# Reordering the global step schedule of a macaron block kernel, with matching changes to the hidden-slot map, logits storage, weight-split placement and Pool's bias work

A Trainium2 kernel in raw Bass, reviewed for correctness before it was run.

## The reference

~~~python
import numpy as np
import jax
import jax.numpy as jnp
def _softmax(x, axis=-1):
    return jax.nn.softmax(x, axis=axis)
def _gelu(x):
    return jax.nn.gelu(x, approximate=True)
def _silu(x):
    return jax.nn.silu(x)
def _sigmoid(x):
    return jax.nn.sigmoid(x)
def _layernorm(x, axis=-1, eps=1e-05):
    m = jnp.mean(x, axis=axis, keepdims=True)
    v = jnp.var(x, axis=axis, keepdims=True)
    return (x - m) / jnp.sqrt(v + eps)
def _scatter_add(tgt, idx, src, axis=0):
    return tgt.at[idx].add(src)
def _segment_sum(src, seg, n):
    return jax.ops.segment_sum(src, seg, n)
kernel_name = 'mk_macaron_d1_jaxref_r8_ca77e4'
def setup_inputs(seed: int=0):
    np.random.seed(seed)
    _w = jnp.asarray
    def _L0_attn_setup():
        import jax, jax.numpy as jnp
        import numpy as np
        import math
        B, S, D = (4, 256, 256)
        QK = D // 8
        EXP = D * 2
        RESIDUAL_DEPTH = 144
        NUM_BLOCKS = 24
        key = jax.random.key(seed)
        k_x, k_e, k_p = jax.random.split(key, 3)
        x = jax.random.normal(k_x, (B, S, D), jnp.float32)
        expand_scale = 0.5 / math.sqrt(RESIDUAL_DEPTH) / 2.0
        project_scale = 1.0 / math.sqrt(RESIDUAL_DEPTH) / 2.0 / NUM_BLOCKS
        expand = expand_scale * jax.random.normal(k_e, (2 * QK + 2 * EXP, D), jnp.float32)
        project = project_scale * jax.random.normal(k_p, (D, EXP), jnp.float32)
        return {'x': x, 'ln_gamma': jnp.ones((D,), jnp.float32), 'ln_beta': jnp.zeros((D,), jnp.float32), 'expand': expand, 'project': project, 'pos_mult': jnp.float32(1.0)}
    _L0_attn_in = _L0_attn_setup()
    def _L0_ffn_setup():
        import jax, jax.numpy as jnp
        import numpy as np
        B, S, D, H = (4, 256, 256, 1024)
        def fwht(x):
            orig_shape = x.shape
            n = orig_shape[-1]
            x = x.reshape(-1, n)
            h = 1
            while h < n:
                xb = x.reshape(-1, n // (2 * h), 2, h)
                a = xb[:, :, 0, :]
                b = xb[:, :, 1, :]
                x = jnp.stack([a + b, a - b], axis=2).reshape(-1, n)
                h *= 2
            scale = jnp.asarray(1.0 / np.sqrt(n), dtype=x.dtype)
            return (x * scale).reshape(orig_shape)
        key = jax.random.key(seed)
        kx, k1, k2, k3 = jax.random.split(key, 4)
        x = jax.random.normal(kx, (B, S, D), dtype=jnp.float32)
        W1 = jax.random.normal(k1, (H, D), dtype=jnp.float32) * (1.0 / np.sqrt(D))
        W2 = jax.random.normal(k2, (D, H), dtype=jnp.float32) * (1.0 / np.sqrt(H))
        W3 = jax.random.normal(k3, (H, D), dtype=jnp.float32) * (1.0 / np.sqrt(D))
        return {'x': x, 'W1': W1, 'W2': W2, 'W3': W3}
    _L0_ffn_in = _L0_ffn_setup()
    _d = {'L0_attn_x': _L0_attn_in['x'], 'L0_attn_ln_gamma': _L0_attn_in['ln_gamma'], 'L0_attn_ln_beta': _L0_attn_in['ln_beta'], 'L0_attn_expand': _L0_attn_in['expand'], 'L0_attn_project': _L0_attn_in['project'], 'L0_attn_pos_mult': _L0_attn_in['pos_mult'], 'L0_ffn_W1': _L0_ffn_in['W1'], 'L0_ffn_W2': _L0_ffn_in['W2'], 'L0_ffn_W3': _L0_ffn_in['W3']}
    _x0 = _d['L0_attn_x']
    _d['L0_attn_x'] = jax.random.normal(jax.random.fold_in(jax.random.key(seed), 1), (2, 512, 256), dtype=_x0.dtype)
    del _x0
    return _d
def reference(L0_attn_x, L0_attn_ln_gamma, L0_attn_ln_beta, L0_attn_expand, L0_attn_project, L0_attn_pos_mult, L0_ffn_W1, L0_ffn_W2, L0_ffn_W3):
    def _L0_attn_ref(x, ln_gamma, ln_beta, expand, project, pos_mult):
        import jax, jax.numpy as jnp
        import numpy as np
        import math
        B, S, D = (4, 256, 256)
        QK = D // 8
        EXP = D * 2
        RESIDUAL_DEPTH = 144
        NUM_BLOCKS = 24
        Bx, Sx, Dx = x.shape
        qk_dim = Dx // 8
        expand_dim = Dx * 2
        v_dim = Dx
        idx = jnp.arange(Sx)
        rel = (idx[None, :] - idx[:, None]).astype(x.dtype)
        causal = idx[None, :] <= idx[:, None]
        attn_mask = jnp.where(causal, jax.nn.softplus(pos_mult) * rel, -jnp.inf)
        mu = x.mean(-1, keepdims=True)
        var = x.var(-1, keepdims=True)
        h = (x - mu) * jax.lax.rsqrt(var + 1e-05) * ln_gamma + ln_beta
        fused = jnp.einsum('bsd,ed->bse', h, expand)
        query = fused[..., :qk_dim]
        key_ = fused[..., qk_dim:2 * qk_dim]
        linear = fused[..., 2 * qk_dim:2 * qk_dim + expand_dim]
        pre_gelu = fused[..., 2 * qk_dim + expand_dim:]
        geglu = linear * jax.nn.gelu(pre_gelu, approximate=False)
        geglu_local = geglu[..., :expand_dim - v_dim]
        value = geglu[..., expand_dim - v_dim:]
        scale = 1.0 / math.sqrt(qk_dim)
        scores = jnp.einsum('bqd,bkd->bqk', query, key_) * scale + attn_mask
        attn = jnp.einsum('bqk,bkd->bqd', jax.nn.softmax(scores, axis=-1), value)
        out = jnp.einsum('bse,de->bsd', jnp.concatenate([geglu_local, attn], axis=-1), project)
        return x + out
    def _L0_ffn_ref(x, W1, W2, W3):
        import jax, jax.numpy as jnp
        import numpy as np
        B, S, D, H = (4, 256, 256, 1024)
        def fwht(x):
            orig_shape = x.shape
            n = orig_shape[-1]
            x = x.reshape(-1, n)
            h = 1
            while h < n:
                xb = x.reshape(-1, n // (2 * h), 2, h)
                a = xb[:, :, 0, :]
                b = xb[:, :, 1, :]
                x = jnp.stack([a + b, a - b], axis=2).reshape(-1, n)
                h *= 2
            scale = jnp.asarray(1.0 / np.sqrt(n), dtype=x.dtype)
            return (x * scale).reshape(orig_shape)
        up_gate = jnp.einsum('bsd,hd->bsh', x, W1)
        up_lin = jnp.einsum('bsd,hd->bsh', x, W3)
        hidden = jax.nn.silu(up_gate) * up_lin
        hidden = fwht(hidden)
        out = jnp.einsum('bsh,dh->bsd', hidden, W2)
        return out
    x = L0_attn_x
    x = x + 0.5 * _L0_ffn_ref(_layernorm(x, axis=-1), L0_ffn_W1, L0_ffn_W2, L0_ffn_W3)
    x = x + _L0_attn_ref(_layernorm(x, axis=-1), L0_attn_ln_gamma, L0_attn_ln_beta, L0_attn_expand, L0_attn_project, L0_attn_pos_mult)
    x = x + 0.5 * _L0_ffn_ref(_layernorm(x, axis=-1), L0_ffn_W1, L0_ffn_W2, L0_ffn_W3)
    return x
_drawn_inputs = setup_inputs
def setup_inputs(seed=0):
    import zlib
    import numpy as np
    out = dict(_drawn_inputs(seed))
    spreads = {'L0_attn_ln_gamma': (1.0, 0.6), 'L0_attn_ln_beta': (0.0, 0.8)}
    factors = {'L0_attn_expand': 8.0, 'L0_attn_project': 8.0}
    for name, (base, spread) in spreads.items():
        noise = np.random.default_rng([zlib.crc32(name.encode()), seed]).standard_normal(out[name].shape)
        drawn = base * np.exp(spread * noise) if base else spread * noise
        out[name] = jnp.asarray(drawn.astype(out[name].dtype))
    for name, factor in factors.items():
        out[name] = (out[name] * factor).astype(out[name].dtype)
    return out
~~~

## The kernel before

This version passed the check below.

Parts that the change does not touch are left out, as marked.

~~~python
from contextlib import ExitStack
import concourse.bass as bass
from concourse import mybir
P = 128
B, S, D, H = 2, 512, 256, 1024
QK, EXP = D // 8, 2 * D
NT = S // P
KD = D // P
NC = H // P
EPS = 1e-5
SCALE = float(QK) ** -0.5
MASKED = 3.0e38
HIDDEN_SLOTS = NC + 1
GATE_BUFS = 3
WARM_UP = 8
COL_Q, COL_K, COL_LOC, COL_VAL = 0, P, 2 * P, 2 * P + 4 * P
EXPAND_COLS = COL_VAL + 2 * D
SPLIT = 512
N_EXPAND_SPLITS = KD * EXPAND_COLS // SPLIT
N_PROJ_SPLITS = (EXP // P) * D // SPLIT
F32 = mybir.dt.float32
F32R = mybir.dt.float32r
ALU = mybir.AluOpType
ACT = mybir.ActivationFunctionType
def tiles(kind, n, b, count=NT):
    return [(kind, n, b, i) for i in range(count)]
def alternate(*lists):
    return [r[n] for n in range(max(map(len, lists))) for r in lists if n < len(r)]
def steps():
    order = tiles("t", 0, 0)
    for f in range(2):
        up = [tiles("up", f, b, NC) for b in range(B)]
        if f == 0:
            order += up[0][:4] + alternate(up[0][4:], tiles("t", 0, 1)) + tiles("had", 0, 0)
        else:
            order += up[0][:1] + tiles("out", 0, 1) + up[0][1:4] + alternate(up[0][4:], tiles("t", 2, 1))
        order += up[1][:1] + tiles("down", f, 0) + up[1][1:]
        if f == 1:
            order += tiles("down", f, 1)
            continue
        order += alternate(tiles("t", 1, 0), tiles("down", 0, 1))
        order += [("q", 0, 0, 0), ("k", 0, 0, 0)] + tiles("loc", 0, 0, KD) + tiles("score", 0, 0)
        order += alternate(tiles("val", 0, 0), tiles("t", 1, 1))
        order += [("q", 0, 1, 0), ("k", 0, 1, 0)] + tiles("loc", 0, 1, KD)
        order += tiles("val", 0, 1)[:2] + alternate(tiles("pt", 0, 0), tiles("val", 0, 1)[2:])
        order += tiles("score", 0, 1) + tiles("av", 0, 0, KD)
        out, pt = tiles("out", 0, 0), tiles("pt", 0, 1)
        order += out[:2] + pt[:1] + out[2:3] + pt[1:2] + out[3:] + pt[2:]
        order += tiles("av", 0, 1, KD) + tiles("t", 2, 0)
    return order
STEPS = steps()
W2S_SPLITS_AFTER = {("up", 0, 0, 6): (0, 1), ("up", 0, 0, 7): (2, 3)}
ATT_SPLITS_AFTER = {("up", 0, 1, 1): (0,), ("up", 0, 1, 3): (1,), ("up", 0, 1, 5): (2,), ("up", 0, 1, 7): (3,),
                    ("down", 0, 1, 0): (4,), ("down", 0, 1, 1): (5,), ("down", 0, 1, 2): (6,)}
def deferred(s, following):
    if s[0] in ("up", "loc", "val"):
        return following[0] in ("up", "loc", "val") or following[:2] == ("t", 1)
    return s[:2] == ("t", 1) and (following[0] == "val" or following[:2] == ("t", 1))
def numbered(kinds):
    return {s: n for n, s in enumerate(s for s in STEPS if s[0] in kinds)}
GATES = numbered({"up", "loc", "val"})
NORMED = numbered({"t"})
ACCS = numbered({"t", "q", "k", "had", "down", "score", "pt", "out"})
SUMS = numbered({"down", "out"})
SOFT = numbered({"pt"})
# ... lines 66 to 75 left out
RING = ring_places()
def banks_of(s):
    return 2 if s[0] in ("up", "loc") else 1
def ring_end(s):
    return RING[s] + banks_of(s)
def occupants(s):
    if s in ACCS:
        return [r for r in ACCS if ACCS[r] == ACCS[s] - 4]
    first = RING[s] - 4
    return [r for r in RING if RING[r] < first + banks_of(s) and ring_end(r) > max(first, 0)] if first + banks_of(s) > 0 else []
def gate_slot(s):
    _, _, b, c = s
    return c if b == 0 else (NC if c == 0 else c - 1)
STATS = [("ffn0", 0), ("ffn0", 1), ("attention", 0), ("attention", 1), ("ffn1", 0), ("ffn1", 1)]
def stat(kind, b):
    return STATS.index((kind, b))
def build_macaron(nc, x_d, w13_d, w2_d, expand_d, proj_d, const_d, gb_d, pos_d, out_d):
    with ExitStack() as ctx:
        def sb(name, shape, dt=F32):
            return ctx.enter_context(nc.sbuf_tensor(name, shape, dt))
        def sem(name):
            return ctx.enter_context(nc.semaphore(name))
        X = sb("residual", [P, B, NT, D])
        w13_raw = sb("w13_raw", [P, 4, 2 * KD * P])
        logits = w13_raw
        with nc.sbuf_tensor("w2_raw", [P, 2, NC * D], F32) as w2_raw:
            pass
        PT = sb("probs_T", [P, 2, NT, S], F32R)
        att_raw = w2_raw[:, :, :].rearrange("p a n -> p (a n)")
        W13 = sb("w13_split", [P, NC, 2, 2 * KD * P], F32R)
        W2 = sb("w2_split", [P, NC, 2, D], F32R)
        w2s = sb("w2_prod_split", [P, 2, NC * D], F32R)
        V = w2s[:, :, :].rearrange("p h (b t d) -> p b t h d", b=B, t=NT)
        WE = sb("expand_split", [P, 2, KD * EXPAND_COLS], F32R)
        WP = sb("proj_split", [P, EXP // P, 2, D], F32R)
        XT = sb("normed_T", [P, B, 2, KD, S], F32R)
        HID = sb("hidden_T", [P, HIDDEN_SLOTS, 2, S], F32R)
        QKS = sb("qk_rows", [P, 2, S], F32R)
# ... lines 114 to 121 left out
        HADR = sb("hadamard", [P, P], F32R)
        gb = sb("gamma_beta", [P, 2 * KD])
        warm = sb("warm", [P, S], mybir.dt.bfloat16)
        NS = len(STATS)
# ... lines 126 to 133 left out
        ring = ctx.enter_context(nc.psum_tensor("ring", [P, 4, 512], F32))
        acc = ctx.enter_context(nc.psum_tensor("acc", [P, 4, 512], F32))
# ... lines 136 to 148 left out
        affine_ready, xt_hi, xt_lo = sem("affine_ready"), sem("xt_hi"), sem("xt_lo")
        x_done = sem("x_done")
        qk_hi, qk_rows = sem("qk_hi"), sem("qk_rows_ready")
        logits_ready, exp_ready, recip_ready, probs_ready = sem("logits_ready"), sem("exp_ready"), sem("recip_ready"), sem("probs_ready")
        pt_hi, pt_lo, av_hi, av_lo = sem("pt_hi"), sem("pt_lo"), sem("av_hi"), sem("av_lo")
        bias_ready, rel_ready, half_ready = sem("bias_ready"), sem("rel_ready"), sem("half_ready")
        warm_ready, table_ready = sem("warm_ready"), sem("table_ready")
        warm_done = sem("warm_done")
        pos_abs, pos_exp, pos_ln, pos_slope = sem("pos_abs"), sem("pos_exp"), sem("pos_ln"), sem("pos_slope")
        def ring_bank(s, n=0):
            return ring[:, (RING[s] + n) % 4]
        def acc_bank(s):
            return acc[:, ACCS[s] % 4]
        def filled(s):
            return (ring_full, ring_end(s)) if s in RING else (acc_full, ACCS[s] + 1)
        def gate_dst(s, part):
            kind, _, b, i = s
            if kind == "up":
                return HID[:, gate_slot(s), part, :]
            if kind == "loc":
                return HID[:, 4 * b + i, part, :]
            return V[:, b, i, part, :]
        def gate_width(s):
            return D if s[0] == "val" else S
        def gate_dst_free(eng, s):
            kind, f, b, i = s
            if kind == "up" and b == 1 and i > 0:
                eng.wait_ge(*filled(("down", f, 0, NT - 1)))
            elif kind == "up" and f == 1:
                eng.wait_ge(*filled(("out", 0, 1 if (b, i) >= (0, 4) else 0, NT - 1)))
            elif kind in ("loc",):
                eng.wait_ge(*filled(("down", 0, 1, NT - 1)))
            elif kind == "val":
                eng.wait_ge(*filled(("had", 0, 0, 3)))
        def xt_free(eng, s):
            _, n, b, _ = s
            if n:
                last = ("up", 0, b, NC - 1) if n == 1 else ("val", 0, b, NT - 1)
                eng.wait_ge(*filled(last))
        def released_by(s):
            kind, f, b, i = s
# ... lines 190 to 206 left out
        def _(sp):
            def load_x(b, t):
                sp.dma_start(X[:, b, t], x_d[b, t * P:(t + 1) * P, :]).then_inc(x_in[b][t], 16)
            def load_w13(c):
                if c >= 4:
                    sp.wait_ge(w13_split, c - 3)
                sp.dma_start(w13_raw[:, c % 4], w13_d[c]).then_inc(w13_in[c], 16)
            for t in (0, 2):
                load_x(0, t)
# ... lines 216 to 225 left out
            sp.dma_start(att_raw[:, 0:KD * EXPAND_COLS], expand_d).then_inc(expand_in, 16)
            sp.dma_start(att_raw[:, KD * EXPAND_COLS:KD * EXPAND_COLS + EXP // P * D], proj_d).then_inc(proj_in, 16)
            for b in range(B):
                for t in range(NT):
# ... lines 230 to 233 left out
        def _(pool):
            nc.gpsimd.memset(minus_half[:], -0.5).then_inc(half_ready, 1)
            nc.gpsimd.memset(warm[:], 0.0).then_inc(warm_ready, 1)
            nc.gpsimd.iota(bias[:], pattern=[[-1, S]], base=S - P, channel_multiplier=1,
                           allow_small_or_imprecise_dtypes=True).then_inc(rel_ready, 1)
            pool.wait_ge(half_ready, 1)
            def columns(kind, b):
                return slice(stat(kind, b) * NT, (stat(kind, b) + 1) * NT)
            def reciprocal_roots(kind, b):
                c = columns(kind, b)
                pool.wait_ge(var_ready, stat(kind, b) + 1)
                nc.gpsimd.tensor_tensor(rstd[:, c], ve[:, c], minus_half[:], ALU.pow).then_inc(rstd_ready, 1)
            def inner_norm_scale(b):
                c, n = columns("attention", b), 5 * b
                var, var_eps, root, scale = (inner[:, b, m] for m in range(4))
                pool.wait_ge(rstd_ready, stat("attention", b) + 1)
                nc.gpsimd.tensor_tensor(var, mv[:, c, 1], rstd[:, c], ALU.mult).then_inc(inner_step, 1)
                pool.wait_ge(inner_step, n + 1)
                nc.gpsimd.tensor_tensor(var, var, rstd[:, c], ALU.mult).then_inc(inner_step, 1)
                pool.wait_ge(inner_step, n + 2)
                nc.gpsimd.tensor_scalar(var_eps, var, EPS, None, ALU.add).then_inc(inner_step, 1)
                pool.wait_ge(inner_step, n + 3)
                nc.gpsimd.tensor_tensor(root, var_eps, minus_half[:], ALU.pow).then_inc(inner_step, 1)
                pool.wait_ge(inner_step, n + 4)
                nc.gpsimd.tensor_tensor(scale, root, rstd[:, c], ALU.mult).then_inc(inner_step, 1)
            def add_outer(b):
                for t in range(NT):
                    n, c = NT * b + t, stat("attention", b) * NT + t
                    if n >= 2:
                        pool.wait_ge(outer_added, n - 1)
                    nc.gpsimd.tensor_scalar(outer[:, t % 2], X[:, b, t], mv[:, c, 0:1], rstd[:, c:c + 1],
                                            ALU.subtract, ALU.mult).then_inc(outer_ready, 1)
                    pool.wait_ge(outer_ready, n + 1)
                    pool.wait_ge(normed_ready, NORMED[("t", 1, b, t)] + 1)
                    nc.gpsimd.tensor_tensor(X[:, b, t], X[:, b, t], outer[:, t % 2], ALU.add).then_inc(outer_added, 1)
            reciprocal_roots("ffn0", 0)
            pool.wait_ge(w2_in, 16)
            for stage in range(3):
                h = 1 << stage
                src = w2_raw[:, stage % 2].rearrange("p (g two r) -> p g two r", two=2, r=h * D)
                dst = w2_raw[:, 1 - stage % 2].rearrange("p (g two r) -> p g two r", two=2, r=h * D)
                if stage:
                    pool.wait_ge(w2_mixed, 2 * stage)
                nc.gpsimd.tensor_tensor(dst[:, :, 0], src[:, :, 0], src[:, :, 1], ALU.add).then_inc(w2_mixed, 1)
                nc.gpsimd.tensor_tensor(dst[:, :, 1], src[:, :, 0], src[:, :, 1], ALU.subtract).then_inc(w2_mixed, 1)
                if stage == 1:
                    reciprocal_roots("ffn0", 1)
            for b in range(B):
                reciprocal_roots("attention", b)
                inner_norm_scale(b)
                add_outer(b)
                if b == 0:
                    pool.wait_ge(rel_ready, 1)
                    pool.wait_ge(pos_slope, 3)
                    nc.gpsimd.tensor_scalar(bias[:], bias[:], pos[:, 5:6], None, ALU.mult).then_inc(rel_ready, 1)
                    pool.wait_ge(rel_ready, 2)
                    nc.gpsimd.affine_select(out=bias[:], in_=bias[:], compare_op=ALU.is_ge, fill=MASKED,
                                            base=S - P, pattern=[[-1, S]], channel_multiplier=1)\
                        .then_inc(bias_ready, 1)
            reciprocal_roots("ffn1", 0)
            reciprocal_roots("ffn1", 1)
        @block.scalar
        def _(act):
            for t in (1, 3):
                act.dma_start(X[:, 0, t], x_d[0, t * P:(t + 1) * P, :]).then_inc(x_in[0][t], 16)
            act.dma_start(const[:], const_d).then_inc(const_in, 16)
            act.dma_start(gb[:], gb_d).then_inc(gb_in, 16)
            act.dma_start(pos[:, 0:1], pos_d.to_broadcast([P, 1])).then_inc(pos_in, 16)
            def split_w13(c):
                act.wait_ge(w13_in[c], 16)
                nc.scalar.activation(W13[:, c, 0], w13_raw[:, c % 4], ACT.Copy).then_inc(w13_hi, 1)
            def split_w2s(n):
                if n == 0:
                    act.wait_ge(w2_mixed, 6)
                r = slice(n * SPLIT, (n + 1) * SPLIT)
                nc.scalar.activation(w2s[:, 0, r], w2_raw[:, 1, r], ACT.Copy).then_inc(w2s_hi, 1)
            def split_att(n):
                act.wait_ge(expand_in if n < N_EXPAND_SPLITS else proj_in, 16)
                src = att_raw[:, n * SPLIT:(n + 1) * SPLIT]
                if n < N_EXPAND_SPLITS:
                    dst = WE[:, 0, n * SPLIT:(n + 1) * SPLIT]
                else:
                    m = n - N_EXPAND_SPLITS
                    dst = WP[:, 2 * m:2 * m + 2, 0, :]
                    src = src.rearrange("p (e d) -> p e d", d=D)
                nc.scalar.activation(dst, src, ACT.Copy).then_inc(att_hi, 1)
            def gate_activation(s):
                n, w = GATES[s], gate_width(s)
# ... lines 322 to 324 left out
                nc.scalar.activation(gated[:, n % GATE_BUFS, 0:w], ring_bank(s)[:, 0:w],
                                     ACT.Silu if s[0] == "up" else ACT.Gelu).then_inc(act_ready, 1)
            def gate_high(s):
                n = GATES[s]
# ... lines 329 to 332 left out
            def position_slope():
                act.wait_ge(pos_abs, 2)
                nc.scalar.activation(pos[:, 2:3], pos[:, 1:2], ACT.Exp, scale=-1.0).then_inc(pos_exp, 1)
                act.wait_ge(pos_exp, 1)
                nc.scalar.activation(pos[:, 3:4], pos[:, 2:3], ACT.Ln, bias=1.0).then_inc(pos_ln, 1)
            def exponentials(b):
                for i in range(NT):
                    n = NT * b + i
                    act.wait_ge(logits_ready, n + 1)
                    row = logits[:, i, 0:(i + 1) * P]
                    nc.scalar.activation(row, row, ACT.Exp, scale=-1.0, bias=soft[:, n, 0:1],
                                         accum_out=soft[:, n, 1:2]).then_inc(exp_ready, 1)
            def transposed_high(s):
                _, f, b, i = s
                xt_free(act, s)
                if f == 1:
                    a = NT * b + i
                    act.wait_ge(affine_ready, KD * (a + 1))
                    src = hfull[:, a % 2]
                else:
                    act.wait_ge(*filled(s))
                    src = acc_bank(s)[:, 0:D]
                nc.scalar.activation(XT[:, b, 0, :, i * P:(i + 1) * P], src.rearrange("p (k m) -> p k m", k=KD),
                                     ACT.Copy).then_inc(xt_hi, 1)
            act.wait_ge(half_ready, 1)
            nc.scalar.activation(pos[:, 5:6], minus_half[:, 0:1], ACT.Silu).then_inc(table_ready, 1)
            split_w13(0)
            pending = None
            for s in STEPS:
# ... lines 362 to 374 left out
                if s == ("up", 0, 0, 2):
                    nc.scalar.activation(HADR[:], had, ACT.Copy).then_inc(had_ready, 1)
                for n in W2S_SPLITS_AFTER.get(s, ()):
                    split_w2s(n)
# ... lines 379 to 382 left out
                if kind == "had":
                    act.wait_ge(*filled(s))
                    nc.scalar.activation(W2[:, 2 * i:2 * i + 2, 0, :],
                                         acc_bank(s).rearrange("p (c d) -> p c d", d=D), ACT.Copy).then_inc(w2_hi, 1)
                if kind in ("q", "k"):
                    act.wait_ge(*filled(s))
                    if b:
                        act.wait_ge(*filled(("score", 0, 0, NT - 1)))
                    which = 0 if kind == "q" else 1
                    nc.scalar.activation(QKS[:, which], acc_bank(s), ACT.Copy,
                                         scale=-1.0 if kind == "q" else 1.0).then_inc(qk_hi, 1)
                if kind == "pt":
                    act.wait_ge(*filled(s))
                    if b:
                        act.wait_ge(*filled(("av", 0, 0, KD - 1)))
                    nc.scalar.activation(PT[:, 0, 0:i + 1, i * P:(i + 1) * P],
                                         acc_bank(s)[:, 0:(i + 1) * P].rearrange("p (j q) -> p j q", q=P),
                                         ACT.Copy).then_inc(pt_hi, 1)
                if kind == "av":
                    act.wait_ge(*filled(s))
                    nc.scalar.activation(HID[:, NT * b + KD + i, 0, :], ring_bank(s), ACT.Copy).then_inc(av_hi, 1)
                if s == ("down", 0, 1, 0):
                    position_slope()
                if s == ("loc", 0, 1, KD - 1):
                    gate_high(s)
                    pending = None
                if s in (("loc", 0, 1, KD - 1), ("score", 0, 1, NT - 1)):
                    exponentials(0 if kind == "loc" else 1)
        @block.vector
        def _(dve):
            def split_w13(c):
                dve.wait_ge(w13_hi, c + 1)
                nc.vector.tensor_tensor(W13[:, c, 1], w13_raw[:, c % 4], W13[:, c, 0].bitcast(F32),
                                        ALU.subtract).then_inc(w13_split, 1)
            def split_w2s(n):
                dve.wait_ge(w2s_hi, n + 1)
                r = slice(n * SPLIT, (n + 1) * SPLIT)
                nc.vector.tensor_tensor(w2s[:, 1, r], w2_raw[:, 1, r], w2s[:, 0, r].bitcast(F32),
                                        ALU.subtract).then_inc(w2s_split, 1)
            def split_att(n):
# ... lines 423 to 426 left out
                else:
                    m = n - N_EXPAND_SPLITS
                    hi, lo = (WP[:, 2 * m:2 * m + 2, h, :] for h in range(2))
                    src = src.rearrange("p (e d) -> p e d", d=D)
                nc.vector.tensor_tensor(lo, src, hi.bitcast(F32), ALU.subtract).then_inc(att_split, 1)
            def statistics(kind, b):
                first = stat(kind, b) * NT
                for t in range(NT):
                    if kind == "ffn0":
                        dve.wait_ge(x_in[b][t], 16)
                    nc.vector.bn_stats(bn[:, first + t], X[:, b, t]).then_inc(bn_done, 1)
                for t in range(NT):
                    dve.wait_ge(bn_done, first + t + 1)
                    nc.vector.bn_aggr(mv[:, first + t], bn[:, first + t]).then_inc(mv_done, 1)
                dve.wait_ge(mv_done, first + NT)
                nc.vector.tensor_scalar(ve[:, first:first + NT], mv[:, first:first + NT, 1], EPS, None, ALU.add)\
# ... lines 443 to 450 left out
            def normed_free(s):
                n = NORMED[s]
                if n >= NT:
                    before = next(r for r in NORMED if NORMED[r] == n - NT)
                    dve.wait_ge(*filled(before))
            def ffn_statistics(f, b):
                if f:
# ... lines 458 to 463 left out
            def attention_statistics(b):
                dve.wait_ge(x_done, SUMS[("down", 0, b, NT - 1)] + 1)
                statistics("attention", b)
            def attention_normalize(b):
# ... lines 468 to 470 left out
            def position_magnitude():
                dve.wait_ge(pos_in, 16)
                nc.vector.tensor_scalar(pos[:, 4:5], pos[:, 0:1], -1.0, None, ALU.mult).then_inc(pos_abs, 1)
                dve.wait_ge(pos_abs, 1)
                nc.vector.tensor_tensor(pos[:, 1:2], pos[:, 0:1], pos[:, 4:5], ALU.max).then_inc(pos_abs, 1)
            def position_slope():
                dve.wait_ge(pos_ln, 1)
                nc.vector.tensor_scalar(pos[:, 4:5], pos[:, 0:1], 0.0, None, ALU.max).then_inc(pos_slope, 1)
                dve.wait_ge(pos_slope, 1)
                nc.vector.tensor_tensor(pos[:, 5:6], pos[:, 4:5], pos[:, 3:4], ALU.add).then_inc(pos_slope, 1)
                dve.wait_ge(pos_slope, 2)
                nc.vector.tensor_scalar(pos[:, 5:6], pos[:, 5:6], 1.0 / SCALE, None, ALU.mult).then_inc(pos_slope, 1)
            def gate(s):
                n, w = GATES[s], gate_width(s)
                linear = ring_bank(s)[:, D:2 * D] if s[0] == "val" else ring_bank(s, 1)
                tile = gated[:, n % GATE_BUFS, 0:w]
                dve.wait_ge(act_ready, n + 1)
                dve.wait_ge(*filled(s))
                nc.vector.tensor_tensor(tile, tile, linear, ALU.mult).then_inc(gate_ready, 1)
            def gate_low(s):
                n = GATES[s]
# ... lines 492 to 495 left out
            def affine(s):
                _, _, b, i = s
                n, a = NORMED[s], NT * b + i
                dve.wait_ge(*filled(s))
                if a >= 2:
                    dve.wait_ge(xt_lo, n - 1)
                for k in range(KD):
                    c = slice(k * P, (k + 1) * P)
                    nc.vector.tensor_scalar(hfull[:, a % 2, c], acc_bank(s)[:, c], gb[:, k:k + 1],
                                            gb[:, KD + k:KD + k + 1], ALU.mult, ALU.add).then_inc(affine_ready, 1)
            def transposed_low(s):
                _, f, b, i = s
# ... lines 508 to 517 left out
            def qk_low(s):
# ... lines 519 to 521 left out
                dve.wait_ge(qk_hi, n + 1)
                nc.vector.scalar_tensor_tensor(part, part.bitcast(F32), mask, acc_bank(s), ALU.mult,
                                               ALU.subtract if kind == "q" else ALU.add).then_inc(qk_rows, 1)
            def negated_logits(s):
                _, _, b, i = s
                w = (i + 1) * P
                dve.wait_ge(*filled(s))
                if b == 0 and i == 0:
                    dve.wait_ge(bias_ready, 1)
                    dve.wait_ge(w13_split, NC)
                if b:
                    dve.wait_ge(*filled(("pt", 0, 0, i)))
                nc.vector.tensor_tensor_reduce(out=logits[:, i, 0:w], in0=acc_bank(s)[:, 0:w],
                                               in1=bias[:, S - w:S], scale=SCALE, scalar=MASKED, op0=ALU.add,
                                               op1=ALU.min, accum_out=soft[:, NT * b + i, 0:1]).then_inc(logits_ready, 1)
            def probabilities(b, i):
                n = NT * b + i
                row = logits[:, i, 0:(i + 1) * P]
                dve.wait_ge(exp_ready, n + 1)
                nc.vector.reciprocal(soft[:, n, 2:3], soft[:, n, 1:2]).then_inc(recip_ready, 1)
                dve.wait_ge(recip_ready, n + 1)
                nc.vector.tensor_scalar(row, row, soft[:, n, 2:3], None, ALU.mult).then_inc(probs_ready, 1)
            def add_product(s):
                kind, _, b, t = s
                dve.wait_ge(*filled(s))
                if kind == "out":
                    dve.wait_ge(outer_added, NT * b + t + 1)
                nc.vector.tensor_tensor(X[:, b, t], X[:, b, t], acc_bank(s)[:, 0:D], ALU.add).then_inc(x_done, 1)
            ffn_statistics(0, 0)
            ffn_normalize(0, 0)
            def low_part(s):
                (transposed_low if s[0] == "t" else gate_low)(s)
            pending = None
            for s in STEPS:
# ... lines 556 to 565 left out
                if pending:
                    low_part(pending)
                pending = s if kind in ("up", "loc", "val") or (kind, f) == ("t", 1) else None
                if s == ("t", 0, 0, 0):
                    split_w13(0)
                if (kind, f, b) == ("up", 0, 0) and i + 2 < NC:
                    split_w13(i + 2)
                if s == ("up", 0, 0, 1):
                    ffn_statistics(0, 1)
                if s == ("up", 0, 0, 2):
                    position_magnitude()
                if s == ("up", 0, 0, 4):
                    ffn_normalize(0, 1)
                for n in W2S_SPLITS_AFTER.get(s, ()):
                    split_w2s(n)
                if kind == "t" and f != 1:
                    transposed_low(s)
                    if s == ("t", 0, 0, NT - 1):
                        split_w13(1)
                if kind == "had":
                    dve.wait_ge(w2_hi, i + 1)
# ... lines 587 to 595 left out
                if kind == "score":
                    negated_logits(s)
                if kind == "pt":
                    dve.wait_ge(pt_hi, SOFT[s] + 1)
                    high, low = (PT[:, h, 0:i + 1, i * P:(i + 1) * P] for h in range(2))
                    nc.vector.tensor_tensor(low, acc_bank(s)[:, 0:(i + 1) * P].rearrange("p (j q) -> p j q", q=P),
                                            high.bitcast(F32), ALU.subtract).then_inc(pt_lo, 1)
                if kind == "av":
                    dve.wait_ge(av_hi, KD * b + i + 1)
                    high, low = (HID[:, NT * b + KD + i, h, :] for h in range(2))
                    nc.vector.tensor_tensor(low, ring_bank(s), high.bitcast(F32), ALU.subtract).then_inc(av_lo, 1)
                if s == ("down", 0, 0, NT - 1):
                    attention_statistics(0)
                if s == ("up", 0, 1, 2):
                    attention_normalize(0)
                if s == ("down", 0, 1, 1):
                    position_slope()
                if s == ("down", 0, 1, NT - 1):
                    attention_statistics(1)
                if s == ("loc", 0, 0, 0):
                    attention_normalize(1)
                if s == ("av", 0, 0, KD - 1):
                    for t in range(NT):
                        probabilities(1, t)
                if s == ("out", 0, 0, NT - 1):
                    ffn_statistics(1, 0)
                if s == ("av", 0, 1, 0):
                    ffn_normalize(1, 0)
                if s == ("out", 0, 1, NT - 1):
                    ffn_statistics(1, 1)
                if s == ("up", 1, 0, 2):
                    ffn_normalize(1, 1)
                if s == ("loc", 0, 1, KD - 1):
                    low_part(s)
                    pending = None
                    for t in range(NT):
                        probabilities(0, t)
        @block.tensor
        def _(pe):
            def mm(out, stationary, moving, start, stop):
                return nc.tensor.matmul(out, stationary, moving, start=start, stop=stop)
            def three(out, stationary, moving, start, stop):
                mm(out, stationary(0), moving(0), start, False)
                mm(out, stationary(0), moving(1), False, False)
# ... lines 640 to 644 left out
            for _ in range(WARM_UP):
                ins = mm(ring[:, 3], warm[:, 0:P], warm[:], True, True)
            ins.then_inc(warm_done, 1)
            pe.wait_ge(warm_done, 1)
            for s in STEPS:
                kind, f, b, i = s
                bank_free(s)
                if kind == "t":
# ... lines 653 to 655 left out
                    for k in range(KD):
                        c = slice(k * P, (k + 1) * P)
                        ins = nc.tensor.transpose(acc_bank(s)[:, c], normed[:, i, c], ident)
                    ins.then_inc(acc_full, 1)
                if kind == "up":
                    pe.wait_ge(xt_lo, NORMED[("t", 2 * f, b, NT - 1)] + 1)
                    pe.wait_ge(w13_split, i + 1)
                    for w in range(2):
                        for k in range(KD):
                            c = slice((w * KD + k) * P, (w * KD + k + 1) * P)
                            ins = three(ring_bank(s, w), lambda h: W13[:, i, h, c], lambda h: XT[:, b, h, k],
                                        k == 0, k == KD - 1)
                        ins.then_inc(ring_full, 1)
                if kind == "had":
                    pe.wait_ge(had_ready, 1)
                    pe.wait_ge(w2s_split, i + 1)
                    r = slice(i * SPLIT, (i + 1) * SPLIT)
                    mm(acc_bank(s), HADR[:], w2s[:, 0, r], True, False)
                    mm(acc_bank(s), HADR[:], w2s[:, 1, r], False, True).then_inc(acc_full, 1)
                if kind == "down":
                    t = slice(i * P, (i + 1) * P)
                    for c in range(NC):
# ... lines 678 to 682 left out
                        ins = three(acc_bank(s)[:, 0:D], lambda h: HID[:, slot, h, t], lambda h: W2[:, c, h],
                                    c == 0, c == NC - 1)
                    ins.then_inc(acc_full, 1)
                if kind in ("q", "k", "loc", "val"):
                    pe.wait_ge(xt_lo, NORMED[("t", 1, b, NT - 1)] + 1)
                    pe.wait_ge(att_split, N_EXPAND_SPLITS)
                if kind in ("q", "k"):
                    at = COL_Q if kind == "q" else COL_K
                    for k in range(KD):
                        c = slice(k * EXPAND_COLS + at, k * EXPAND_COLS + at + P)
                        ins = three(acc_bank(s), lambda h: WE[:, h, c], lambda h: XT[:, b, h, k], k == 0, k == KD - 1)
                    ins.then_inc(acc_full, 1)
                if kind == "loc":
                    for w in range(2):
                        for k in range(KD):
                            at = k * EXPAND_COLS + COL_LOC + (2 * i + w) * P
                            c = slice(at, at + P)
                            ins = three(ring_bank(s, w), lambda h: WE[:, h, c], lambda h: XT[:, b, h, k],
                                        k == 0, k == KD - 1)
                        ins.then_inc(ring_full, 1)
                if kind == "val":
                    t = slice(i * P, (i + 1) * P)
                    for k in range(KD):
                        c = slice(k * EXPAND_COLS + COL_VAL, k * EXPAND_COLS + COL_VAL + 2 * D)
                        ins = three(ring_bank(s), lambda h: XT[:, b, h, k, t], lambda h: WE[:, h, c],
                                    k == 0, k == KD - 1)
                    ins.then_inc(ring_full, 1)
                if kind == "score":
                    pe.wait_ge(qk_rows, 2 * b + 2)
                    w = (i + 1) * P
                    mm(acc_bank(s)[:, 0:w], QKS[:, 0, i * P:w], QKS[:, 1, 0:w], True, True).then_inc(acc_full, 1)
                if kind == "pt":
                    pe.wait_ge(probs_ready, SOFT[s] + 1)
                    for j in range(i + 1):
                        c = slice(j * P, (j + 1) * P)
                        ins = nc.tensor.transpose(acc_bank(s)[:, c], logits[:, i, c], ident)
                    ins.then_inc(acc_full, 1)
                if kind == "av":
                    pe.wait_ge(pt_lo, NT * (b + 1))
                    pe.wait_ge(gate_lo, GATES[("val", 0, b, NT - 1)] + 1)
                    c = slice(i * P, (i + 1) * P)
                    for j in range(NT):
                        ins = three(ring_bank(s)[:, j * P:S], lambda h: V[:, b, j, h, c],
                                    lambda h: PT[:, h, j, j * P:S], j == 0, j == NT - 1)
                    ins.then_inc(ring_full, 1)
                if kind == "out":
                    t = slice(i * P, (i + 1) * P)
                    for e in range(EXP // P):
                        if i == 0 and e == 0:
                            pe.wait_ge(gate_lo, GATES[("loc", 0, b, KD - 1)] + 1)
                            pe.wait_ge(att_split, N_EXPAND_SPLITS + N_PROJ_SPLITS)
                        if i == 0 and e >= KD:
                            pe.wait_ge(av_lo, KD * b + e - KD + 1)
                        ins = three(acc_bank(s)[:, 0:D], lambda h: HID[:, NT * b + e, h, t], lambda h: WP[:, e, h],
                                    e == 0, e == EXP // P - 1)
                    ins.then_inc(acc_full, 1)
def kernel(L0_attn_x, L0_attn_ln_gamma, L0_attn_ln_beta, L0_attn_expand, L0_attn_project, L0_attn_pos_mult,
           L0_ffn_W1, L0_ffn_W2, L0_ffn_W3):
    import numpy as np
    import concourse.bacc as bacc
    from concourse.bass_utils import run_bass_kernel_spmd
    x = np.ascontiguousarray(L0_attn_x)
    w13 = np.stack([np.asarray(L0_ffn_W1), np.asarray(L0_ffn_W3)]).reshape(2, NC, P, KD, P)
# ... lines 746 to 766 left out
    args = [nc.dram_tensor(f"{name}_in", a.shape, mybir.dt.from_np(a.dtype), kind="ExternalInput").ap()
            for name, a in arrays.items()]
    out = nc.dram_tensor("out", x.shape, F32, kind="ExternalOutput").ap()
# ... lines 770 to 773 left out
~~~

## The change

The change tightens the static schedule that ACT, DVE and PE follow. Transposes for attention are interleaved with the last up-projections. The first batch's scores run between down-projections, and both batches' scores are finished before the probability transposes. To allow this, each batch's logits get their own packed rows, and the concatenated attention input moves to hidden slots that become free earlier. The distance bias and the attention weight splits are also computed earlier, and more warm-up matmuls run first.

~~~diff
--- before.py
+++ after.py
@@ -11,9 +11,9 @@
 SCALE = float(QK) ** -0.5
 MASKED = 3.0e38
 HIDDEN_SLOTS = NC + 1
 GATE_BUFS = 3
-WARM_UP = 8
+WARM_UP = 16
 COL_Q, COL_K, COL_LOC, COL_VAL = 0, P, 2 * P, 2 * P + 4 * P
 EXPAND_COLS = COL_VAL + 2 * D
 SPLIT = 512
 N_EXPAND_SPLITS = KD * EXPAND_COLS // SPLIT
@@ -32,27 +32,27 @@
         up = [tiles("up", f, b, NC) for b in range(B)]
         if f == 0:
             order += up[0][:4] + alternate(up[0][4:], tiles("t", 0, 1)) + tiles("had", 0, 0)
         else:
-            order += up[0][:1] + tiles("out", 0, 1) + up[0][1:4] + alternate(up[0][4:], tiles("t", 2, 1))
-        order += up[1][:1] + tiles("down", f, 0) + up[1][1:]
+            order += up[0][:1] + tiles("out", 0, 1)[2:] + up[0][1:4] + alternate(tiles("t", 2, 1), up[0][4:])
+        order += up[1][:1] + tiles("down", f, 0)
         if f == 1:
-            order += tiles("down", f, 1)
+            order += up[1][1:] + tiles("down", f, 1)
             continue
-        order += alternate(tiles("t", 1, 0), tiles("down", 0, 1))
-        order += [("q", 0, 0, 0), ("k", 0, 0, 0)] + tiles("loc", 0, 0, KD) + tiles("score", 0, 0)
-        order += alternate(tiles("val", 0, 0), tiles("t", 1, 1))
-        order += [("q", 0, 1, 0), ("k", 0, 1, 0)] + tiles("loc", 0, 1, KD)
-        order += tiles("val", 0, 1)[:2] + alternate(tiles("pt", 0, 0), tiles("val", 0, 1)[2:])
-        order += tiles("score", 0, 1) + tiles("av", 0, 0, KD)
+        order += up[1][1:4] + alternate(tiles("t", 1, 0), up[1][4:])
+        down, val = tiles("down", 0, 1), tiles("val", 0, 0)
+        order += down[:1] + [("q", 0, 0, 0), ("k", 0, 0, 0)] + down[1:2] + [("loc", 0, 0, 0)] + tiles("score", 0, 0)
+        order += down[2:] + [("loc", 0, 0, 1)] + val[:1] + alternate(val[1:], tiles("t", 1, 1))
+        order += [("q", 0, 1, 0), ("k", 0, 1, 0)] + tiles("loc", 0, 1, KD) + tiles("score", 0, 1)
+        order += tiles("val", 0, 1)[:2] + tiles("pt", 0, 0) + tiles("val", 0, 1)[2:] + tiles("av", 0, 0, KD)
         out, pt = tiles("out", 0, 0), tiles("pt", 0, 1)
-        order += out[:2] + pt[:1] + out[2:3] + pt[1:2] + out[3:] + pt[2:]
-        order += tiles("av", 0, 1, KD) + tiles("t", 2, 0)
+        order += out[:1] + pt[:1] + out[1:2] + pt[1:2] + out[2:3] + pt[2:] + out[3:]
+        order += tiles("av", 0, 1, KD) + tiles("t", 2, 0) + tiles("out", 0, 1)[:2]
     return order
 STEPS = steps()
-W2S_SPLITS_AFTER = {("up", 0, 0, 6): (0, 1), ("up", 0, 0, 7): (2, 3)}
-ATT_SPLITS_AFTER = {("up", 0, 1, 1): (0,), ("up", 0, 1, 3): (1,), ("up", 0, 1, 5): (2,), ("up", 0, 1, 7): (3,),
-                    ("down", 0, 1, 0): (4,), ("down", 0, 1, 1): (5,), ("down", 0, 1, 2): (6,)}
+W2S_SPLITS_AFTER = {("up", 0, 0, 5): (0,), ("up", 0, 0, 6): (1, 2), ("up", 0, 0, 7): (3,)}
+ATT_SPLITS_AFTER = {("down", 0, 0, 1): (0,), ("down", 0, 0, 2): (1, 2), ("down", 0, 0, 3): (3,),
+                    ("up", 0, 1, 1): (4,), ("up", 0, 1, 2): (5,), ("up", 0, 1, 3): (6,)}
 def deferred(s, following):
     if s[0] in ("up", "loc", "val"):
         return following[0] in ("up", "loc", "val") or following[:2] == ("t", 1)
     return s[:2] == ("t", 1) and (following[0] == "val" or following[:2] == ("t", 1))
@@ -82,8 +82,10 @@
     if s in ACCS:
         return [r for r in ACCS if ACCS[r] == ACCS[s] - 4]
     first = RING[s] - 4
     return [r for r in RING if RING[r] < first + banks_of(s) and ring_end(r) > max(first, 0)] if first + banks_of(s) > 0 else []
+def cat_slot(b, e):
+    return (NC - 1 if e == 0 else e - 1) if b == 0 else NT - 1 + e
 def gate_slot(s):
     _, _, b, c = s
     return c if b == 0 else (NC if c == 0 else c - 1)
 STATS = [("ffn0", 0), ("ffn0", 1), ("attention", 0), ("attention", 1), ("ffn1", 0), ("ffn1", 1)]
@@ -95,10 +97,10 @@
             return ctx.enter_context(nc.sbuf_tensor(name, shape, dt))
         def sem(name):
             return ctx.enter_context(nc.semaphore(name))
         X = sb("residual", [P, B, NT, D])
-        w13_raw = sb("w13_raw", [P, 4, 2 * KD * P])
-        logits = w13_raw
+        raw = sb("w13_raw", [P, B * P * sum(range(1, NT + 1))])
+        w13_raw = raw[:, 0:4 * 2 * KD * P].rearrange("p (r n) -> p r n", r=4)
         with nc.sbuf_tensor("w2_raw", [P, 2, NC * D], F32) as w2_raw:
             pass
         PT = sb("probs_T", [P, 2, NT, S], F32R)
         att_raw = w2_raw[:, :, :].rearrange("p a n -> p (a n)")
@@ -154,8 +156,11 @@
         bias_ready, rel_ready, half_ready = sem("bias_ready"), sem("rel_ready"), sem("half_ready")
         warm_ready, table_ready = sem("warm_ready"), sem("table_ready")
         warm_done = sem("warm_done")
         pos_abs, pos_exp, pos_ln, pos_slope = sem("pos_abs"), sem("pos_exp"), sem("pos_ln"), sem("pos_slope")
+        def logits(b, i):
+            at = P * (b * sum(range(1, NT + 1)) + sum(range(1, i + 1)))
+            return raw[:, at:at + (i + 1) * P]
         def ring_bank(s, n=0):
             return ring[:, (RING[s] + n) % 4]
         def acc_bank(s):
             return acc[:, ACCS[s] % 4]
@@ -165,20 +170,21 @@
             kind, _, b, i = s
             if kind == "up":
                 return HID[:, gate_slot(s), part, :]
             if kind == "loc":
-                return HID[:, 4 * b + i, part, :]
+                return HID[:, cat_slot(b, i), part, :]
             return V[:, b, i, part, :]
         def gate_width(s):
             return D if s[0] == "val" else S
         def gate_dst_free(eng, s):
             kind, f, b, i = s
             if kind == "up" and b == 1 and i > 0:
                 eng.wait_ge(*filled(("down", f, 0, NT - 1)))
             elif kind == "up" and f == 1:
-                eng.wait_ge(*filled(("out", 0, 1 if (b, i) >= (0, 4) else 0, NT - 1)))
+                held = [r for r in range(B) for e in range(EXP // P) if cat_slot(r, e) == gate_slot(s)]
+                eng.wait_ge(*filled(("out", 0, held[0] if held else 0, NT - 1)))
             elif kind in ("loc",):
-                eng.wait_ge(*filled(("down", 0, 1, NT - 1)))
+                eng.wait_ge(*filled(("down", 0, 0 if (b, i) == (0, 0) else 1, NT - 1)))
             elif kind == "val":
                 eng.wait_ge(*filled(("had", 0, 0, 3)))
         def xt_free(eng, s):
             _, n, b, _ = s
@@ -277,20 +283,18 @@
                 nc.gpsimd.tensor_tensor(dst[:, :, 0], src[:, :, 0], src[:, :, 1], ALU.add).then_inc(w2_mixed, 1)
                 nc.gpsimd.tensor_tensor(dst[:, :, 1], src[:, :, 0], src[:, :, 1], ALU.subtract).then_inc(w2_mixed, 1)
                 if stage == 1:
                     reciprocal_roots("ffn0", 1)
+            pool.wait_ge(rel_ready, 1)
+            pool.wait_ge(pos_slope, 3)
+            nc.gpsimd.tensor_scalar(bias[:], bias[:], pos[:, 5:6], None, ALU.mult).then_inc(rel_ready, 1)
+            pool.wait_ge(rel_ready, 2)
+            nc.gpsimd.affine_select(out=bias[:], in_=bias[:], compare_op=ALU.is_ge, fill=MASKED,
+                                    base=S - P, pattern=[[-1, S]], channel_multiplier=1).then_inc(bias_ready, 1)
             for b in range(B):
                 reciprocal_roots("attention", b)
                 inner_norm_scale(b)
                 add_outer(b)
-                if b == 0:
-                    pool.wait_ge(rel_ready, 1)
-                    pool.wait_ge(pos_slope, 3)
-                    nc.gpsimd.tensor_scalar(bias[:], bias[:], pos[:, 5:6], None, ALU.mult).then_inc(rel_ready, 1)
-                    pool.wait_ge(rel_ready, 2)
-                    nc.gpsimd.affine_select(out=bias[:], in_=bias[:], compare_op=ALU.is_ge, fill=MASKED,
-                                            base=S - P, pattern=[[-1, S]], channel_multiplier=1)\
-                        .then_inc(bias_ready, 1)
             reciprocal_roots("ffn1", 0)
             reciprocal_roots("ffn1", 1)
         @block.scalar
         def _(act):
@@ -338,9 +342,9 @@
             def exponentials(b):
                 for i in range(NT):
                     n = NT * b + i
                     act.wait_ge(logits_ready, n + 1)
-                    row = logits[:, i, 0:(i + 1) * P]
+                    row = logits(b, i)
                     nc.scalar.activation(row, row, ACT.Exp, scale=-1.0, bias=soft[:, n, 0:1],
                                          accum_out=soft[:, n, 1:2]).then_inc(exp_ready, 1)
             def transposed_high(s):
                 _, f, b, i = s
@@ -399,16 +403,17 @@
                                          acc_bank(s)[:, 0:(i + 1) * P].rearrange("p (j q) -> p j q", q=P),
                                          ACT.Copy).then_inc(pt_hi, 1)
                 if kind == "av":
                     act.wait_ge(*filled(s))
-                    nc.scalar.activation(HID[:, NT * b + KD + i, 0, :], ring_bank(s), ACT.Copy).then_inc(av_hi, 1)
-                if s == ("down", 0, 1, 0):
+                    nc.scalar.activation(HID[:, cat_slot(b, KD + i), 0, :], ring_bank(s), ACT.Copy).then_inc(av_hi, 1)
+                if s == ("down", 0, 0, 0):
                     position_slope()
                 if s == ("loc", 0, 1, KD - 1):
                     gate_high(s)
                     pending = None
-                if s in (("loc", 0, 1, KD - 1), ("score", 0, 1, NT - 1)):
-                    exponentials(0 if kind == "loc" else 1)
+                    exponentials(0)
+                if s == ("score", 0, 1, NT - 1):
+                    exponentials(1)
         @block.vector
         def _(dve):
             def split_w13(c):
                 dve.wait_ge(w13_hi, c + 1)
@@ -528,16 +533,14 @@
                 dve.wait_ge(*filled(s))
                 if b == 0 and i == 0:
                     dve.wait_ge(bias_ready, 1)
                     dve.wait_ge(w13_split, NC)
-                if b:
-                    dve.wait_ge(*filled(("pt", 0, 0, i)))
-                nc.vector.tensor_tensor_reduce(out=logits[:, i, 0:w], in0=acc_bank(s)[:, 0:w],
+                nc.vector.tensor_tensor_reduce(out=logits(b, i), in0=acc_bank(s)[:, 0:w],
                                                in1=bias[:, S - w:S], scale=SCALE, scalar=MASKED, op0=ALU.add,
                                                op1=ALU.min, accum_out=soft[:, NT * b + i, 0:1]).then_inc(logits_ready, 1)
             def probabilities(b, i):
                 n = NT * b + i
-                row = logits[:, i, 0:(i + 1) * P]
+                row = logits(b, i)
                 dve.wait_ge(exp_ready, n + 1)
                 nc.vector.reciprocal(soft[:, n, 2:3], soft[:, n, 1:2]).then_inc(recip_ready, 1)
                 dve.wait_ge(recip_ready, n + 1)
                 nc.vector.tensor_scalar(row, row, soft[:, n, 2:3], None, ALU.mult).then_inc(probs_ready, 1)
@@ -573,9 +576,9 @@
                 if s == ("up", 0, 0, 1):
                     ffn_statistics(0, 1)
                 if s == ("up", 0, 0, 2):
                     position_magnitude()
-                if s == ("up", 0, 0, 4):
+                if s == ("up", 0, 0, 3):
                     ffn_normalize(0, 1)
                 for n in W2S_SPLITS_AFTER.get(s, ()):
                     split_w2s(n)
                 if kind == "t" and f != 1:
@@ -601,19 +604,19 @@
                     nc.vector.tensor_tensor(low, acc_bank(s)[:, 0:(i + 1) * P].rearrange("p (j q) -> p j q", q=P),
                                             high.bitcast(F32), ALU.subtract).then_inc(pt_lo, 1)
                 if kind == "av":
                     dve.wait_ge(av_hi, KD * b + i + 1)
-                    high, low = (HID[:, NT * b + KD + i, h, :] for h in range(2))
+                    high, low = (HID[:, cat_slot(b, KD + i), h, :] for h in range(2))
                     nc.vector.tensor_tensor(low, ring_bank(s), high.bitcast(F32), ALU.subtract).then_inc(av_lo, 1)
                 if s == ("down", 0, 0, NT - 1):
                     attention_statistics(0)
                 if s == ("up", 0, 1, 2):
                     attention_normalize(0)
-                if s == ("down", 0, 1, 1):
+                if s == ("down", 0, 0, 1):
                     position_slope()
                 if s == ("down", 0, 1, NT - 1):
                     attention_statistics(1)
-                if s == ("loc", 0, 0, 0):
+                if s == ("loc", 0, 0, 1):
                     attention_normalize(1)
                 if s == ("av", 0, 0, KD - 1):
                     for t in range(NT):
                         probabilities(1, t)
@@ -624,11 +627,9 @@
                 if s == ("out", 0, 1, NT - 1):
                     ffn_statistics(1, 1)
                 if s == ("up", 1, 0, 2):
                     ffn_normalize(1, 1)
-                if s == ("loc", 0, 1, KD - 1):
-                    low_part(s)
-                    pending = None
+                if s == ("score", 0, 1, NT - 1):
                     for t in range(NT):
                         probabilities(0, t)
         @block.tensor
         def _(pe):
@@ -714,9 +715,9 @@
                 if kind == "pt":
                     pe.wait_ge(probs_ready, SOFT[s] + 1)
                     for j in range(i + 1):
                         c = slice(j * P, (j + 1) * P)
-                        ins = nc.tensor.transpose(acc_bank(s)[:, c], logits[:, i, c], ident)
+                        ins = nc.tensor.transpose(acc_bank(s)[:, c], logits(b, i)[:, c], ident)
                     ins.then_inc(acc_full, 1)
                 if kind == "av":
                     pe.wait_ge(pt_lo, NT * (b + 1))
                     pe.wait_ge(gate_lo, GATES[("val", 0, b, NT - 1)] + 1)
@@ -732,9 +733,9 @@
                             pe.wait_ge(gate_lo, GATES[("loc", 0, b, KD - 1)] + 1)
                             pe.wait_ge(att_split, N_EXPAND_SPLITS + N_PROJ_SPLITS)
                         if i == 0 and e >= KD:
                             pe.wait_ge(av_lo, KD * b + e - KD + 1)
-                        ins = three(acc_bank(s)[:, 0:D], lambda h: HID[:, NT * b + e, h, t], lambda h: WP[:, e, h],
+                        ins = three(acc_bank(s)[:, 0:D], lambda h: HID[:, cat_slot(b, e), h, t], lambda h: WP[:, e, h],
                                     e == 0, e == EXP // P - 1)
                     ins.then_inc(acc_full, 1)
 def kernel(L0_attn_x, L0_attn_ln_gamma, L0_attn_ln_beta, L0_attn_expand, L0_attn_project, L0_attn_pos_mult,
            L0_ffn_W1, L0_ffn_W2, L0_ffn_W3):
~~~

## The check

The check is the build for the chip, then a run in the instruction-level simulator with its race detector on. The run must end, and the outputs must be finite and agree with the reference within bounds. The ways it can end:

A. it passes
B. a data race: two accesses to the same memory (SBUF, PSUM or DRAM) that nothing orders, a PSUM bank conflict among them
C. a semaphore race: a wait that different increments can meet, or an increment or clear that is not ordered with a wait and can change what the wait sees
D. deadlock or hang: instructions wait on each other for ever, whether the build finds the cycle, the simulator stops, or the run times out
E. NaN or inf turns up in an output or on the way
F. wrong values: finite, but they differ from the reference by more than the check allows
G. a read of memory that was never written or still holds another tile's data, or an access out of bounds
H. the build refuses the kernel: no space, an operand or instruction that the hardware rules do not allow, or a check of the builder such as low-precision accumulation
I. the chip stops the program with an error

## The review, before the run

The riskiest part is the new `steps()`, since all three compute engines walk it and every `filled(...)` count derives from it. Only the accumulator sequence changes. The relative order of "up", "loc", "val" and "av" is as before, so `RING` and `GATES` keep their numbers. The "t" order is also the same, so `NORMED`, `normed_free` and the `xt_lo` counts hold.

**Accumulator banks.** The new numbers are:
- t(1,0) 16–19, down(0,1,0) 20, q 21, k 22, down(0,1,1) 23
- score(0,0) 24–27, down(0,1,2..3) 28–29, t(1,1) 30–33
- q/k of batch 1 34–35, score(0,1) 36–39, pt(0,0) 40–43

Each bank waits for the entry four earlier. For example, score 24 waits for down 20, down 28 waits for score 24, and pt 40 waits for score 36. Every consumer handles that entry at an earlier step without needing a later PE step. The mixed run 44–51 of out and pt, then t(2,0) 52–55 and out(0,1) 56–59, checks the same way.

**Hidden slots.** `cat_slot` gives batch 0 slots 7,0,1,2 and batch 1 slots 3..6.
- down(0,1) reads slots 8 and 0..6, so slot 7 is free after down(0,0,3). That is what loc(0,0,0) now waits for.
- loc(0,0,1) and loc(0,1,*) wait for down(0,1,3).
- The av writes to 1,2,5,6 follow a `filled(av)` that comes after down(0,1) on PE.
- In the second FFN, slots 0,1,2,7 wait for out(0,0,3), and slots 3..6 wait for out(0,1,3). up(1,0,3) follows out(0,1,3) in the order.
- Slot 8 has no attention holder, and down(0,1) had finished with it.
- Both the av writes and the out reads use `cat_slot`.

**Logits.** Rows start at 128·(10b + i(i+1)/2): 0, 128, 384, 768 for batch 0 and 1280 upward for batch 1, ending at 2560. They are disjoint, so dropping the wait on pt(0,0,i) is sound. Keeping it would have deadlocked, because score(0,1) now precedes pt(0,0). The overlap with `w13_raw` (the first 2048 floats) stays guarded by `dve.wait_ge(w13_split, NC)`.

**Softmax chain.** ACT runs `exponentials(0)` at loc(0,1,1), after all batch 0 scores. DVE runs `probabilities(0, t)` after score(0,1,3). ACT flushes loc(0,1,1)'s high part before the exponentials, so DVE's low part at score(0,1,0) can complete. `probabilities(1, t)` at av(0,0,1) needs `exponentials(1)` from score(0,1,3). Increment order matches `SOFT`.

**Deferral.** up followed by t(1) is deferred; t(1,0) followed by up is not. `affine` waits `xt_lo` n−1. For t(1,0,2) that is 9, met at step up(0,1,4). For t(1,1,2) it is 13, met at val(0,0,2). For t(1,1,3), now directly after t(1,1,2), it is 14, met at val(0,0,3).

**Pool.** The bias now precedes the attention statistics and waits for `pos_slope` 3. DVE produces that at down(0,0,1) from ACT's Ln at down(0,0,0). Neither depends on Pool's later work, so there is no cycle. `rel_ready` still goes 1, then 2.

**Splits.** All four W2 product splits and all seven attention splits appear once, in ascending order, on both engines. PE asks for 5 at q and 7 at out. `PT` reuses the memory of `w2_raw`; its first write follows pt, hence `probs_ready`, hence DVE's last split.

**QKS, XT, X.** QKS is rewritten after score(0,0,3). val(0,b,3) is still the last reader of XT for its batch. `out` additions still wait for `outer_added`.

**Space.** `raw` grows from 8 to 10 KiB per partition. The visible buffers come to about 183.5 KiB and the hidden ones to roughly 20. The Trainium skill's SBUF page gives about 208 KiB usable, so this fits.

**Warm-up.** Sixteen matmuls rewrite one bank, and PE waits for the last.

Arithmetic is unchanged. The place deserving least trust is the interleaving of t(1,0) with up(0,1), because the pending logic in both engine loops is partly out of view.

Chances: A 0.87, B 0.04, C 0.01, D 0.04, E 0.005, F 0.01, G 0.01, H 0.01, I 0.005.

Forecast: A

## The result

The version passed the check.

## Why

The reordered schedule passed, so every wait was met and the race detector found nothing. No earlier try and no run with one edit left out is shown. The slips named below come from reading the code and are not run.

**Logits.** Rows of batch 0 start at 0, 128, 384 and 768. Rows of batch 1 start at 1280 and end at 2560, which is the size of `raw`.
- Nothing is overwritten, so the wait on `filled(("pt", 0, 0, i))` could go.
- Keeping it would have hung the kernel. In DVE's order score(0,1,0) comes first, and `probabilities(0, t)` follows score(0,1,3). DVE would wait at score(0,1,0) for PE's pt(0,0,0), which waits for `probs_ready` from the later DVE step.
- The overlap with `w13_raw` is closed by `dve.wait_ge(w13_split, NC)`, before DVE's first logits write.

**Hidden slots.** down(0,1) reads slots 8 and 0 to 6. `cat_slot(0, 0)` is 7, last read by down(0,0,3), so loc(0,0,0) may run before down(0,1) ends.
- With the old wait on down(0,1,3), the following cycle would be likely. In order stand loc(0,0,0), score(0,0,0) and down(0,1,2). ACT would stand at loc(0,0,0) waiting for PE's down(0,1,3). DVE would stand at score(0,0,0) with that step's low part pending on ACT. PE would stand at down(0,1,2), number 28, whose bank holds score(0,0,0), number 24, not yet consumed by DVE.
- The old slot 0 without that wait would destroy up(0,1,1) while two down steps still read it.

**Distance bias.** Pool now computes it before `reciprocal_roots("attention", 0)`, so `pos_slope` must reach 3 earlier.
- ACT's part moves to down(0,0,0) and DVE's to down(0,0,1). Both stand before `attention_normalize(0)` at up(0,1,2).
- Left at down(0,1,1), DVE's part would stand after that normalization. The normalization needs Pool's root, and Pool would be waiting for `pos_slope`.

**Second normalization.** `attention_normalize(1)` moves from loc(0,0,0) to loc(0,0,1).
- The new order is loc(0,0,0), score(0,0), down(0,1,2), down(0,1,3), loc(0,0,1). `attention_statistics(1)` runs at down(0,1,3).
- At the old place, DVE would wait for a root that Pool can form only from statistics DVE computes later.

**Softmax order.** ACT runs `exponentials(0)` at loc(0,1,1) and `exponentials(1)` at score(0,1,3). DVE runs `probabilities(0, t)` at score(0,1,3) and `probabilities(1, t)` at av(0,0,1). The shared counters therefore still rise as `NT * b + i`.

**Banks and counts.** Accumulator numbers change, and each bank still follows the entry four earlier: down(0,1,2) at 28 follows score 24, and pt(0,0,0) at 40 follows score 36. The order inside the ring kinds, "t", SUMS and SOFT is unchanged. `PT` reuses `w2_raw` only after the last attention split, now at up(0,1,3).

**Not settled.** The bodies of `released_by`, `ring_places`, `attention_normalize` and the pending logic are left out, in whole or in part. The pass shows they work with the new order, not by which lines. It also does not show which of the moved waits was needed and which PE's program order already implied.

## On a chip

No chip run is shown. By the Trainium skill's PSUM page, two engines in one bank and quadrant at once raise an error on the chip. The code guards each bank with semaphore waits, but the release lines are partly left out. The skill's ScalarE page calls its activation functions table fits with their own error; the margin of Exp, Gelu and Silu against the bounds is not shown.

## The review in hindsight

The forecast was right. The deciding step was recounting the schedule instead of trusting it: the accumulator numbers 16 to 59, the slot map 7,0,1,2 and 3 to 6, and the row offsets up to 2560. It also saw that keeping the wait on pt(0,0,i) would have hung the kernel, which explains why that line was removed.

There are two real gaps.
- The review never treats the move of `attention_normalize(1)` from loc(0,0,0) to loc(0,0,1). In the new order `attention_statistics(1)` at down(0,1,3) stands between those two steps, so the old anchor would likely have deadlocked, and the move needed its own line.
- It says ACT flushes the high part at loc(0,1,1), and names score(0,1,0) as the next step, but does not note that `deferred` therefore answers False there, where it answered True when a val followed. Whether the explicit `gate_high(s)` could then run twice depends on lines left out. The pass shows no harm from it, not which lines prevent it.

## What to carry to other kernels

When a shared step list is reordered, list every action tied to a named step (`if s == ...`) and check that its producer still stands earlier in each engine's order, an engine waiting on itself through another one included. Recheck predicates that look at the following step, since their answer can change without an edit. When a consumer moves earlier, ask of each buffer it writes who reads the old contents last, and whether the old wait would now point at a later step.
